# A change to a kernel

A Trainium2 kernel in raw Bass. Each change is traced through the code before it is run; then its result is given, and at the end why.

## The inputs

From the reference program:

~~~python
kernel_name = 'mk_xattn_ffn_d1_seqx_r2_5c1a54'
~~~

The reference program's inputs, by name, type and shape:

~~~text
x: float32 [2, 1024, 2048]
ctx_4096: float32 [2, 2048, 2048]
L0_xattn_x1_scale: float32 [1]
L0_xattn_x1_zp: float32 [1]
L0_xattn_x2_scale: float32 [1]
L0_xattn_x2_zp: float32 [1]
L0_ffn_w_gate: float32 [1024, 2048]
L0_ffn_s_wgate: float32 [1024]
L0_ffn_w_up: float32 [1024, 2048]
L0_ffn_s_wup: float32 [1024]
L0_ffn_w_down: float32 [2048, 1024]
L0_ffn_s_wdown: float32 [2048]
L0_ffn_inv_gate: float32 [2048]
L0_ffn_inv_up: float32 [2048]
L0_ffn_inv_inter: float32 [1024]
~~~

## The kernel

This version passes the check below. Parts that the changes do not touch are left out, as marked.

~~~python
import concourse.bass as bass
from concourse import mybir
from contextlib import ExitStack
EPS = 1e-5
QUANT_FLOOR = 1e-8
INV_QMAX = 1.0 / 127.0
LIMIT = 10.0
CENTRE = 128.0
EXPONENT = 0x7F800000
def build(nc, x, ctx_t, params, w_gu, sw_gu, w_dn, sw_dn, inv_gate, inv_up, inv_inter, out):
    fp32, fp16, bf16 = mybir.dt.float32, mybir.dt.float16, mybir.dt.bfloat16
    u8, i8, u32 = mybir.dt.uint8, mybir.dt.int8, mybir.dt.uint32
    ALU, ACT, AX = mybir.AluOpType, mybir.ActivationFunctionType, mybir.AxisListType
    B, M, D = x.shape
    I = inv_inter.shape[0]
    P = 128
    NT = B * M // P
    KT = D // P
    KI = I // P
    CW = 512
    NCH = D // CW
    KB = 1024
    G1 = NT * NCH
    QUADS = B * NCH * 4
    S2, S3 = G1, 2 * G1
    x_f = x.rearrange("b m d -> (b m) d")
    out_f = out.rearrange("b m d -> (b m) d")
    x2_d = nc.dram_tensor("x2_scratch", (NT * P, D), fp32).ap()
    qi_d = nc.dram_tensor("qi_scratch", (NT * P, I), fp16).ap()
    hb_d = nc.dram_tensor("h_scratch", (NT * P, D), bf16).ap()
    gate_d = nc.dram_tensor("gate_scratch", (NT * P, I), fp32).ap()
    with ExitStack() as stack:
        base = (nc.sbuf_base + 63) // 64 * 64
        def at(name, kb, shape, dt):
            return nc.alloc_sbuf_tensor_at(name, shape, dt, offset=base + int(kb * KB))
        def sem(name):
            return stack.enter_context(nc.semaphore(name))
        def unit_kb(u):
            return 8 * u
        raw = at("w_raw", 0, [P, 17, 4 * CW], fp32)
        wsl = at("w_slots", 0, [P, 17, 2, 4, CW], fp16)
        c0, c1, st0 = 136, 152, 168
        ctx_s = [at(f"ctx_slot{i}", kb, [P, KT, CW], fp16) for i, kb in enumerate((c0, c1, unit_kb(9), unit_kb(11)))]
        st_kb = (st0, unit_kb(15), unit_kb(16))
        stage = [at(f"ctx_stage{i}", kb, [P, 4, CW], fp32) for i, kb in enumerate(st_kb)]
        xa_kb = [unit_kb(u) for u in (14, 5, 6, 7)]
        xb_kb = [unit_kb(u) for u in range(4)]
        X = [at(f"x_tile{m}", kb, [P, D], fp32)
             for m, kb in enumerate(xa_kb + xb_kb + xa_kb + list(st_kb) + xa_kb[:1])]
        q1_kb = (unit_kb(13), 176, unit_kb(8), unit_kb(8) + 4, 180, unit_kb(13) + 4, unit_kb(4), unit_kb(4) + 4)
        q1T = [at(f"q1T{m}", q1_kb[m % 8 if m < 12 else (4, 5, 0, 1)[m - 12]], [P, KT, P], fp16) for m in range(NT)]
        xq = at("x_q16", 184, [P, D], fp16)
        xi8 = at("x_i8", 188, [P, D], i8)
        cu8 = at("ctx_u8", 190, [P, 2, 4, CW], u8)
        acc = at("ctx_colacc", 194, [P, 4, CW], fp16)
        colb = at("col_bias", 198, [P, 4, CW], fp32)
        xs = [at(f"x2_and_xs{i}", kb, [P, D], fp32) for i, kb in enumerate((c0, c1 + 8, c1))]
        invg_b = at("inv_gate_b", c0 + 8, [P, D], fp32)
        hbu = [at(f"h_again{s}", c0 + 8 + 4 * s, [P, D], bf16) for s in range(2)]
        invu_b = at("inv_up_b", c1, [P, D], fp32)
        qT = [at("qT_even", st0, [P, KT, P], fp16), at("qT_odd", st0 + 4, [P, KT, P], fp16)]
        invi_b = at("inv_inter_b", 176, [P, I], fp32)
        q16 = at("q_f16", 180, [P, D], fp16)
        hb = at("h_bf16", 184, [P, D], bf16)
        gg = at("gate_again", 184, [P, 2, CW], fp32)
        q8 = at("q_i8", 188, [P, D], i8)
        swgu_b = at("gate_up_scales_b", 190, [P, 4, CW], fp32)
        qi16 = [at("qi_f16_even", 190, [P, I], fp16), at("qi_f16_odd", 192, [P, I], fp16)]
        gu = at("gate_or_up", 198, [P, 2, CW], fp32)
        inter = at("inter", 202, [P, I], bf16)
        qi8 = at("qi_i8", 204, [P, I], i8)
        junk_early = at("abs_junk_early", 190, [P, 4 * CW], u8)
        junk_late = at("abs_junk_late", 176, [P, 4 * CW], u8)
        junk_down = at("abs_junk_down", unit_kb(16), [P, 4 * CW], u8)
        swd_b = at("down_scales_b", c0, [P, NCH, CW], fp32)
        qiT = [at(f"qiT{s}", (c0 + 8 if s < 4 else c1 - 8) + 2 * s, [P, KI, P], fp16) for s in range(8)]
        X2 = [at(f"x2_tile{s}", unit_kb(8 + s), [P, D], fp32) for s in range(8)]
        tmp = at("down_tmp", 180, [P, 2, CW], fp32)
        ones = at("ones", 206, [P, P], fp16)
        eye = at("identity", 206.25, [P, P], fp16)
        smalls = at("small_operands", 206.5, [P, 340], fp32)
        assert base + 207.828125 * KB <= nc.sbuf_usable_end
        used = [0]
        def small(n):
            used[0] += n
            assert used[0] <= 340
            return smalls[:, used[0] - n:used[0]]
        tcol, trow, tback, tspread = small(32), small(32), small(32), small(32)
        stats = small(NCH * 6)
# ... lines 90 to 100 left out
        tmax, tquad, tall = small(1), small(4), small(1)
        wsc, wisc = small(5), small(5)
        amax, amax_i, rq, rq_i = small(1), small(1), small(2), small(1)
        sx = small(4)
        si = small(NT)
        ps = stack.enter_context(nc.psum_tensor("ps", [P, 8, CW], fp32))
        params_in, scalars_ready, setup, const_ready = sem("params_in"), sem("scalars_ready"), sem("setup"), sem("const_ready")
        x_loaded = [sem(f"x_loaded{i}") for i in range(8)]
        x2_stored = [sem(f"x2_stored{i}") for i in range(8)]
        q1t_ready = [sem(f"q1t_ready{i}") for i in range(4)]
        pe_turned, turned_out = sem("pe_turned"), sem("turned_out")
        c_loaded = [sem(f"c_loaded{i}") for i in range(3)]
        c_quant, c_cast = sem("c_quant"), sem("c_cast")
        c3_quant, c3_cast = sem("c3_quant"), sem("c3_cast")
        acc_step, acc_ready, colsum_done, colbias_ready = sem("acc_step"), sem("acc_ready"), sem("colsum_done"), sem("colbias_ready")
        mv_ready, stats_ready, ln_ready = sem("mv_ready"), sem("stats_ready"), sem("ln_ready")
        x_quantised, xq_ready = sem("x_quantised"), sem("xq_ready")
        pe_done, evac_done, adj_done = sem("pe_done"), sem("evac_done"), sem("adj_done")
        pool_chain = sem("pool_chain")
        w_loaded = [sem(f"w_loaded{i}") for i in range(24)]
        abs_done, wmax_ready = sem("abs_done"), sem("wmax_ready")
        scale_step, wsc_ready, hi_done, lo_done = sem("scale_step"), sem("wsc_ready"), sem("hi_done"), sem("lo_done")
        swgu_in, swd_in, sw_scaled = sem("swgu_in"), sem("swd_in"), sem("sw_scaled")
        invg_in, invu_in, invi_in = sem("invg_in"), sem("invu_in"), sem("invi_in")
        x2_loaded = [sem(f"x2_loaded{i}") for i in range(3)]
        hb_ready, hb_stored, xs_ready = sem("hb_ready"), sem("hb_stored"), sem("xs_ready")
        hbu_loaded = [sem("hbu_loaded0"), sem("hbu_loaded1")]
        q_step, rq_ready, q8_written, q16_ready = sem("q_step"), sem("rq_ready"), sem("q8_written"), sem("q16_ready")
        qT_ready = [sem("qT_ready0"), sem("qT_ready1")]
        silu_done, gate_stored = sem("silu_done"), [sem("gate_stored0"), sem("gate_stored1")]
        gate_loaded = [sem("gate_loaded0"), sem("gate_loaded1")]
        inter_step, inter_made, rterm_ready = sem("inter_step"), sem("inter_made"), sem("rterm_ready")
        qi8_written, qi16_ready = sem("qi8_written"), sem("qi16_ready")
        qi_stored = [sem("qi_stored0"), sem("qi_stored1")]
        qiT_ready = [sem(f"qiT_ready{s}") for s in range(8)]
        x2r_loaded = [sem(f"x2r_loaded{s}") for s in range(8)]
        down_ready, res_done = sem("down_ready"), sem("res_done")
        out_stored = [sem(f"out_stored{s}") for s in range(8)]
# ... lines 139 to 148 left out
        JOBS = 2 * NT
        order3 = [(t, c) for t in range(NT) for c in range(NCH)]
        tile_end3 = [NCH * (t + 1) for t in range(NT)]
        def bank(e):
            return e % 5 if e < S2 else e % 8
        def bank_free(e):
            return max([p + 1 for p in range(max(0, e - 8), e) if bank(p) == bank(e)], default=0)
        DVE_ROUNDS, DVE_SMOOTHS = 3, 2
        def row_buffer(n):
            return n % 3 if n < NT - 1 else n % 2
        def row_buffer_free(n):
            if n < 3:
                return 0
            return n - 2 if n < NT - 1 else NT - 2 if n == NT - 1 else NT - 3 if n == NT else n - 1
        abs_at = {3: ((2, 0), (2, 1)), 4: ((2, 2), (2, 3)), 5: ((3, 0), (3, 1)), 6: ((3, 2), (3, 3)),
                  19: ((4, 0), (4, 1), (5, 0), (5, 1)), 21: ((6, 0), (6, 1), (7, 0), (7, 1))}
        scale_at = {7: 2, 20: 3, 22: 4}
        split_at = {8 + g: (2 + g // 4, g % 4) for g in range(8)}
        split_at.update({22 + g: (4 + g // 2, g % 2) for g in range(8)})
        group_of = (0, 1, 2, 2, 3, 3, 4, 4)
        group_granules = ((0, 4), (4, 8), (8, 16), (16, 20), (20, 24))
        quads_at = {0: (5,), 1: (6,), 2: (7, 8), 3: (9, 10), 4: (11, 12), 5: (13,), 6: (14,), 7: (15,)}
# ... lines 171 to 177 left out
        for g in range(G1 + 1):
            first = n
            while n < G1 and (g == G1 or n < g and n - first < 2 and bias_step[chunk_of[n]] < g):
                n += 1
            adjust_at.append(range(first, n))
        def plain(q):
            return q + 1 - (q + 1) // 4
        def granules(p):
            return 4 if p < 4 else 2
        def raw_unit(p, g):
            return 4 * p + g + 1 if p < 4 else 2 * (p - 4) + g
        def unit(p, g):
            return (raw_unit(p, g) - 1) % 17
        def granule_no(p, g):
            return 4 * p + g if p < 4 else 16 + 2 * (p - 4) + g
        block = stack.enter_context(nc.Block())
        @block.sync
        def _(sp):
            def load_x(m):
                if 4 <= m < 8:
                    sp.wait_ge(c_quant, plain((12, 13, 14, 14)[m - 4]))
                elif 8 <= m < 12:
                    sp.wait_ge(x2_stored[m % 8], stored(m - 8))
                elif m == 13:
                    sp.wait_ge(c3_cast, QUADS // 4)
                elif m in (12, 14):
                    sp.wait_ge(c_quant, plain(30 if m == 12 else 29))
                elif m == 15:
                    sp.wait_ge(x2_stored[0], stored(8))
                if m == 0:
                    sp.dma_start(X[0][:, 0:D // 2], x_f[0:P, 0:D // 2]).then_inc(x_loaded[0], 16)
                    return
                sp.dma_start(X[m][:, :], x_f[m * P:(m + 1) * P, :]).then_inc(x_loaded[m % 8], 16)
            def transpose_x(m):
                sp.wait_ge(xq_ready, m + 1)
                if m >= 12:
                    sp.wait_ge(pe_done, tile_end[(4, 5, 8, 9)[m - 12]])
                n = by_dma.index(m)
                sp.dma_start_transpose(q1T[m][:, :, :], xq[:, :]).then_inc(q1t_ready[n % 4], 16)
            def stored(m):
                return (16 if m < 8 else 32) + (48 if m % 8 < 4 else 0)
            def store_chunk(c):
                for m in range(4):
                    sp.wait_ge(adj_done, 4 * c + m + 1)
                    sp.dma_start(x2_d[m * P:(m + 1) * P, c * CW:(c + 1) * CW], X[m][:, c * CW:(c + 1) * CW])\
                      .then_inc(x2_stored[m], 16)
            def store_x2(m):
                sp.wait_ge(adj_done, tile_end[m])
                sp.dma_start(x2_d[m * P:(m + 1) * P, :], X[m][:, :]).then_inc(x2_stored[m % 8], 16)
            def load_w(p, g):
                src = w_gu[p, g] if p < 4 else w_dn[p - 4, g]
                sp.dma_start(raw[:, raw_unit(p, g), :], src).then_inc(w_loaded[granule_no(p, g)], 16)
            def load_x2(t):
                if t < 3:
                    sp.wait_ge(pe_done, chunk_end[4 + min(t, 1)])
                else:
                    sp.wait_ge(q8_written, row_buffer_free(t))
                sp.wait_ge(x2_stored[t % 8], stored(t))
                sp.dma_start(xs[row_buffer(t)][:, :], x2_d[t * P:(t + 1) * P, :]).then_inc(x2_loaded[row_buffer(t)], 16)
            def load_hb(n):
                t = n - NT
                sp.wait_ge(xs_ready, max(NT, n - 1))
                sp.wait_ge(hb_stored, 16 * (t + 1))
                sp.dma_start(hbu[n % 2][:, :], hb_d[t * P:(t + 1) * P, :]).then_inc(hbu_loaded[n % 2], 16)
            def transpose_q(n):
                sp.wait_ge(q16_ready, n + 1)
                if n < 2:
                    sp.wait_ge(x2_stored[12 % 8], 32)
                else:
                    sp.wait_ge(pe_done, S2 + 2 * (n - 2) + 2)
                sp.dma_start_transpose(qT[n % 2][:, :, :], q16[:, :]).then_inc(qT_ready[n % 2], 16)
            def load_gate(t, h):
                sp.wait_ge(gate_stored[h], 16 * (t + 1))
                if t == 0:
                    sp.wait_ge(xs_ready, NT)
                    sp.wait_ge(hb_stored, 16 * NT)
                else:
                    sp.wait_ge(inter_made, 2 * (t - 1) + h + 1)
                sp.dma_start(gg[:, h, :], gate_d[t * P:(t + 1) * P, h * CW:(h + 1) * CW]).then_inc(gate_loaded[h], 16)
            def store_qi(t):
                sp.wait_ge(qi16_ready, t + 1)
                sp.dma_start(qi_d[t * P:(t + 1) * P, :], qi16[t % 2][:, :]).then_inc(qi_stored[t % 2], 16)
            def fetch_qi(t):
                sp.wait_ge(qi_stored[t % 2], 16 * (t // 2 + 1))
                if t < 8:
                    sp.wait_ge(xs_ready, JOBS)
                else:
                    sp.wait_ge(pe_done, S3 + tile_end3[t - 8])
                sp.dma_start_transpose(qiT[t % 8][:, :, :], qi_d[t * P:(t + 1) * P, :]).then_inc(qiT_ready[t % 8], 16)
            def fetch_x2(t):
                if t < 8:
                    sp.wait_ge(pe_done, S2 + 2 * (JOBS - 1) + t // 4 + 1)
                else:
                    sp.wait_ge(out_stored[t % 8], 16)
                sp.dma_start(X2[t % 8][:, :], x2_d[t * P:(t + 1) * P, :]).then_inc(x2r_loaded[t % 8], 16)
# ... lines 273 to 324 left out
            for n in range(JOBS):
# ... lines 326 to 362 left out
                if NT <= n < NT + 4:
                    p = 4 + n - NT
                    sp.wait_ge(pe_done, S2 + JOBS)
                    load_w(p, 0)
                    load_w(p, 1)
                if n == JOBS - 3:
                    sp.wait_ge(q8_written, JOBS - 1)
                    sp.dma_start(swd_b.rearrange("p a b -> p (a b)"), sw_dn.partition_broadcast(P)).then_inc(swd_in, 16)
                if n == JOBS - 2:
# ... lines 372 to 386 left out
            for c in range(NCH):
                sp.wait_ge(res_done, tile_end3[fetch_last] - NCH + c + 1)
                sp.dma_start(out_f[fetch_last * P:(fetch_last + 1) * P, c * CW:(c + 1) * CW],
                             X2[fetch_last % 8][:, c * CW:(c + 1) * CW]).then_inc(out_stored[fetch_last % 8], 16)
            for s in range(7):
                sp.wait_ge(out_stored[s], 32)
            sp.wait_ge(out_stored[7], 16 + 16 * NCH)
        @block.scalar
        def _(act):
            act.preload_act_table(ACT.Silu)
            def load_quad(q):
                if q >= 3 and q % 4 == 2:
                    act.wait_ge(c3_quant, (q - 3) // 4 + 1)
                elif q >= 3:
                    act.wait_ge(c_quant, plain(q - 3))
                act.dma_start(stage[q % 3].rearrange("p a b -> p (a b)"), ctx_t[q]).then_inc(c_loaded[q % 3], 16)
            def cast_quad(q):
                j, kq = q // 4, q % 4
                if kq == 3:
                    act.wait_ge(c_loaded[q % 3], 16 * (q // 3 + 1))
                    act.wait_ge(c_cast, plain(q - 2))
                    nc.scalar.activation(cu8[:, q % 2, :, :], stage[q % 3][:, :, :], ACT.Identity, bias=qp[:, 3:4],
                                         scale=is2[:, 0:1]).then_inc(c3_quant, 1)
                    return
                act.wait_ge(c_quant, plain(q))
                for ahead in ((q + 2, q + 3) if kq == 0 and q else (q + 3,)):
                    if ahead < QUADS and (kq < 2 or ahead % 4 != 2):
                        load_quad(ahead)
                if j >= 4:
                    act.wait_ge(pe_done, chunk_end[j - 4])
                nc.scalar.activation(ctx_s[j % 4][:, 4 * kq:4 * kq + 4, :], cu8[:, q % 2, :, :], ACT.Copy,
                                     bias=-CENTRE).then_inc(c_cast, 1)
            def quantise_x(m):
                if m >= 4:
                    act.wait_ge(ln_ready, m + 1)
                    act.wait_ge(xq_ready, m)
                    nc.scalar.activation(xi8[:, :], X[m][:, :], ACT.Identity, bias=b1[:, m:m + 1],
                                         scale=a1[:, m:m + 1]).then_inc(x_quantised, 1)
                act.wait_ge(x_quantised, m + 1)
                if m - 1 in turned:
# ... lines 427 to 431 left out
            def col_bias(j):
                act.wait_ge(colsum_done, j + 1)
                if j >= 4:
                    act.wait_ge(adj_done, chunk_end[j - 4])
                nc.scalar.activation(colb[:, j % 4, :], ps[:, 7, :], ACT.Identity, bias=0.0,
                                     scale=cbs[:, 0:1]).then_inc(colbias_ready, 1)
            def w_abs(p, g):
                n = granule_no(p, g)
                act.wait_ge(w_loaded[n], 16)
                if n == 0:
                    act.wait_ge(c_cast, plain(QUADS - 1))
                elif n == 8:
                    act.wait_ge(pe_done, tile_end[15])
                elif n == 16:
                    act.wait_ge(lo_done, 32)
                if n:
                    act.wait_ge(abs_done, n)
                junk = junk_early if n < 8 else junk_late if n < 16 else junk_down
                nc.scalar.activation(junk[:, :], raw[:, raw_unit(p, g), :], ACT.Abs,
                                     accum_out=wsum[:, n:n + 1]).then_inc(abs_done, 1)
            def w_hi(p, g):
                n, u, s = 2 * granule_no(p, g), unit(p, g), group_of[p]
                act.wait_ge(wsc_ready, s + 1)
                if n == 0:
                    act.wait_ge(x2_stored[4], 16)
                elif n == 32:
                    act.wait_ge(abs_done, 24)
                hi = wsl[:, u, 0, :, :].rearrange("p a b -> p (a b)")
                for a in range(2):
                    if n:
                        act.wait_ge(lo_done, n)
                    nc.scalar.activation(hi[:, a * 2 * CW:(a + 1) * 2 * CW], raw[:, raw_unit(p, g), a * 2 * CW:(a + 1) * 2 * CW],
                                         ACT.Identity, bias=0.0, scale=wsc[:, s:s + 1]).then_inc(hi_done, 1)
            def h_bf16(t):
                act.wait_ge(ln_ready, NT + t + 1)
                if t == 0:
                    act.wait_ge(q1t_ready[3], 32)
                else:
                    act.wait_ge(xs_ready, t)
                    act.wait_ge(hb_stored, 16 * t)
                nc.scalar.activation(hb[:, :], xs[row_buffer(t)][:, :], ACT.Identity, bias=b2[:, t % 2:t % 2 + 1],
                                     scale=a2[:, t % 2:t % 2 + 1]).then_inc(hb_ready, 1)
                act.wait_ge(hb_ready, t + 1)
                act.dma_start(hb_d[t * P:(t + 1) * P, :], hb[:, :]).then_inc(hb_stored, 16)
            def round_q(n):
                act.wait_ge(rq_ready, n + 1)
                act.wait_ge(q16_ready, n)
                nc.scalar.activation(q8[:, :], xs[row_buffer(n)][:, :], ACT.Identity, bias=0.0,
                                     scale=rq[:, n % 2:n % 2 + 1]).then_inc(q8_written, 1)
            def cast_q(n):
                act.wait_ge(q8_written, n + 1)
                if n:
                    act.wait_ge(qT_ready[(n - 1) % 2], 16 * ((n - 1) // 2 + 1))
                else:
                    act.wait_ge(pe_done, tile_end[12])
                nc.scalar.activation(q16[:, :], q8[:, :], ACT.Copy).then_inc(q16_ready, 1)
            def silu(n, h):
                act.wait_ge(evac_done, S2 + 2 * n + h + 1)
                nc.scalar.activation(gu[:, h, :], gu[:, h, :], ACT.Silu).then_inc(silu_done, 1)
                act.wait_ge(silu_done, 2 * n + h + 1)
                act.dma_start(gate_d[n * P:(n + 1) * P, h * CW:(h + 1) * CW], gu[:, h, :]).then_inc(gate_stored[h], 16)
            def cast_qi(t):
                act.wait_ge(qi8_written, t + 1)
                if t >= 2:
                    act.wait_ge(qi_stored[t % 2], 16 * (t // 2))
                nc.scalar.activation(qi16[t % 2][:, :], qi8[:, :], ACT.Copy).then_inc(qi16_ready, 1)
# ... lines 498 to 556 left out
        def _(pool):
            steps = [0]
            def link(ins):
                steps[0] += 1
                ins.then_inc(pool_chain, 1)
                pool.wait_ge(pool_chain, steps[0])
            link(nc.gpsimd.memset(ones[:, :], 1.0))
            nc.gpsimd.affine_select(eye[:, :], ones[:, :], [[-1, P]], ALU.is_equal, 0.0, base=0,
                                    channel_multiplier=1).then_inc(const_ready, 1)
            link(nc.gpsimd.memset(nhalf, -0.5))
            def ln1_scalars(m):
                pool.wait_ge(mv_ready, m + 1)
                mean, var = mv1[:, 2 * m:2 * m + 1], mv1[:, 2 * m + 1:2 * m + 2]
                link(nc.gpsimd.tensor_scalar(ptmp, var, EPS, 1.0, ALU.add, ALU.mult))
                link(nc.gpsimd.tensor_tensor(ptmp, ptmp, nhalf, ALU.pow))
                link(nc.gpsimd.tensor_scalar(a1[:, m:m + 1], ptmp, is1[:, 0:1], 1.0, ALU.mult, ALU.mult))
                link(nc.gpsimd.tensor_tensor(pneg, mean, a1[:, m:m + 1], ALU.mult))
                nc.gpsimd.tensor_scalar(b1[:, m:m + 1], pneg, -1.0, z1c[:, 0:1], ALU.mult, ALU.add).then_inc(ln_ready, 1)
            def ln2_scalars(t):
                s = t % 2
                pool.wait_ge(mv_ready, NT + t + 1)
                pool.wait_ge(ln_ready, NT + t)
                mean, var = mv2[:, 2 * s:2 * s + 1], mv2[:, 2 * s + 1:2 * s + 2]
                link(nc.gpsimd.tensor_scalar(ptmp, var, EPS, 1.0, ALU.add, ALU.mult))
                link(nc.gpsimd.tensor_tensor(a2[:, s:s + 1], ptmp, nhalf, ALU.pow))
                link(nc.gpsimd.tensor_tensor(pneg, mean, a2[:, s:s + 1], ALU.mult))
                nc.gpsimd.tensor_scalar(b2[:, s:s + 1], pneg, -1.0, 0.0, ALU.mult, ALU.add).then_inc(ln_ready, 1)
            def smooth(n):
                if n < NT:
                    pool.wait_ge(hb_ready, n + 1)
                    if n == DVE_SMOOTHS:
                        pool.wait_ge(invg_in, 16)
                        pool.wait_ge(xs_ready, n)
                    src, row = hb, invg_b
                else:
                    pool.wait_ge(hbu_loaded[n % 2], 16 * ((n - NT) // 2 + 1))
                    pool.wait_ge(q8_written, row_buffer_free(n))
                    if n == NT:
                        pool.wait_ge(invu_in, 16)
                    src, row = hbu[n % 2], invu_b
                nc.gpsimd.tensor_tensor(xs[row_buffer(n)][:, :], src[:, :], row[:, :], ALU.mult).then_inc(xs_ready, 1)
            def adjust(g):
                (m, c), j = groups[g], chunk_of[g]
                pool.wait_ge(evac_done, g + 1)
                pool.wait_ge(colbias_ready, j + 1)
                part = X[m][:, c * CW:(c + 1) * CW]
                nc.gpsimd.tensor_tensor(part, part, colb[:, j % 4, :], ALU.add).then_inc(adj_done, 1)
            def cast_last_quad(j):
                q = 4 * j + 3
                pool.wait_ge(c3_quant, j + 1)
                if j >= 4:
                    pool.wait_ge(pe_done, chunk_end[j - 4])
                nc.gpsimd.tensor_scalar(ctx_s[j % 4][:, 12:16, :], cu8[:, q % 2, :, :], -CENTRE, 1.0, ALU.add,
                                        ALU.mult).then_inc(c3_cast, 1)
            pool.wait_ge(scalars_ready, 1)
            for m in range(3):
                ln1_scalars(m)
            cast_last_quad(0)
            ln1_scalars(3)
            for g in range(G1):
                for q in quads_at.get(g, ()):
                    if q % 4 == 3:
                        cast_last_quad(q // 4)
                if g in stats_at:
                    ln1_scalars(stats_at[g])
                if g == 57:
                    ln2_scalars(0)
                if g == 61:
                    ln2_scalars(1)
                for n in adjust_at[g]:
                    adjust(n)
            for n in adjust_at[G1]:
                adjust(n)
            for n in range(DVE_SMOOTHS, JOBS):
                if n < NT:
                    ln2_scalars(n)
                smooth(n)
        @block.vector
        def _(dve):
            n_setup, n_q, n_inter, n_scale = [0], [0], [0], [0]
            def link(ins, semaphore, count):
                count[0] += 1
                ins.then_inc(semaphore, 1)
                dve.wait_ge(semaphore, count[0])
            def cast_done(q):
                if q % 4 == 3:
                    dve.wait_ge(c3_cast, q // 4 + 1)
                else:
                    dve.wait_ge(c_cast, plain(q))
            def quant_quad(q):
                if q % 4 == 3:
                    return
                dve.wait_ge(c_loaded[q % 3], 16 * (q // 3 + 1))
                if q >= 2:
                    cast_done(q - 2)
                nc.vector.tensor_scalar(cu8[:, q % 2, :, :], stage[q % 3][:, :, :], is2[:, 0:1], qp[:, 3:4],
                                        ALU.mult, ALU.add).then_inc(c_quant, 1)
            def turn_out(m):
                for half in range(2):
                    n = 2 * turned.index(m) + half
                    dve.wait_ge(pe_turned, n + 1)
                    nc.vector.tensor_copy(q1T[m][:, 8 * half:8 * half + 8, :].rearrange("p a b -> p (a b)"),
                                          ps[:, 5 + half, :].bitcast(fp16)).then_inc(turned_out, 1)
            def col_add(q):
                j, kq = q // 4, q % 4
                cast_done(q)
                part = ctx_s[j % 4][:, 4 * kq:4 * kq + 4, :]
                if kq == 1:
                    if j >= 1:
                        dve.wait_ge(colsum_done, j)
                    ins = nc.vector.tensor_tensor(acc[:, :, :], ctx_s[j % 4][:, 0:4, :], part, ALU.add)
                else:
                    dve.wait_ge(acc_step, 2 * j + kq - 1)
                    ins = nc.vector.tensor_tensor(acc[:, :, :], acc[:, :, :], part, ALU.add)
                ins.then_inc(acc_ready if kq == 3 else acc_step, 1)
            def row_stats(src, mv, n):
                if n >= 1:
                    dve.wait_ge(mv_ready, n)
                for c in range(NCH):
                    ins = nc.vector.bn_stats(stats[:, 6 * c:6 * c + 6], src[:, c * CW:(c + 1) * CW])
                ins.then_inc(stats_ready, 1)
                dve.wait_ge(stats_ready, n + 1)
                nc.vector.bn_aggr(mv, stats).then_inc(mv_ready, 1)
            def quantise_x(m):
                dve.wait_ge(ln_ready, m + 1)
                if m >= 1:
                    dve.wait_ge(xq_ready, m)
                nc.vector.tensor_scalar(xi8[:, :], X[m][:, :], a1[:, m:m + 1], b1[:, m:m + 1], ALU.mult,
                                        ALU.add).then_inc(x_quantised, 1)
            def ln1_stats(m):
                dve.wait_ge(x_loaded[m % 8], 16 * (m // 8 + 1 + (m % 8 == 0)))
                row_stats(X[m], mv1[:, 2 * m:2 * m + 2], m)
            def ln2_stats(t):
                dve.wait_ge(x2_loaded[row_buffer(t)], 16 * (t // 3 + 1))
                if t >= 2:
                    dve.wait_ge(ln_ready, NT + t - 1)
                row_stats(xs[row_buffer(t)], mv2[:, t % 2 * 2:t % 2 * 2 + 2], NT + t)
            def evacuate(g):
                m, c = groups[g]
                dve.wait_ge(pe_done, g + 1)
                part = X[m][:, c * CW:(c + 1) * CW]
                nc.vector.scalar_tensor_tensor(part, ps[:, bank(g), :], s12[:, 0:1], part,
                                               ALU.mult, ALU.add).then_inc(evac_done, 1)
            def w_scale(s):
                first, end = group_granules[s]
                power = wsc[:, s:s + 1]
                dve.wait_ge(abs_done, end)
                nc.vector.tensor_reduce(tcol[:, 0:1], wsum[:, first:end], AX.X, ALU.max).then_inc(wmax_ready, 1)
                dve.wait_ge(wmax_ready, s + 1)
                link(nc.vector.transpose(trow, tcol), scale_step, n_scale)
                link(nc.vector.tensor_reduce(tmax, trow, AX.X, ALU.max), scale_step, n_scale)
                for b in range(3):
                    nc.vector.tensor_copy(tquad[0:1, b:b + 1], tmax[32 * b:32 * b + 1, 0:1])
                link(nc.vector.tensor_copy(tquad[0:1, 3:4], tmax[96:97, 0:1]), scale_step, n_scale)
                one = tall[0:1, 0:1]
                link(nc.vector.tensor_reduce(one, tquad[0:1, 0:4], AX.X, ALU.max), scale_step, n_scale)
                link(nc.vector.tensor_scalar(one, one, 1e-30, None, ALU.max), scale_step, n_scale)
                link(nc.vector.tensor_scalar(one.bitcast(u32), one.bitcast(u32), EXPONENT, EXPONENT,
                                             ALU.bitwise_and, ALU.bitwise_xor), scale_step, n_scale)
                link(nc.vector.tensor_scalar(one, one, 8192.0, None, ALU.mult), scale_step, n_scale)
                for b in range(3):
                    nc.vector.tensor_copy(tback[32 * b:32 * b + 1, 0:32], one.to_broadcast([1, 32]))
                link(nc.vector.tensor_copy(tback[96:97, 0:32], one.to_broadcast([1, 32])), scale_step, n_scale)
                link(nc.vector.transpose(tspread, tback), scale_step, n_scale)
                nc.vector.tensor_copy(power, tspread[:, 0:1]).then_inc(wsc_ready, 1)
                dve.wait_ge(wsc_ready, s + 1)
                link(nc.vector.reciprocal(wisc[:, s:s + 1], power), scale_step, n_scale)
            def sw_scale(p):
                dve.wait_ge(swgu_in if p < 4 else swd_in, 16)
                row = swgu_b[:, p, :] if p < 4 else swd_b[:, p - 4, :]
                nc.vector.tensor_scalar(row, row, wisc[:, group_of[p]:group_of[p] + 1], None, ALU.mult).then_inc(sw_scaled, 1)
            def w_lo(p, g):
                n, u, s = 2 * granule_no(p, g), unit(p, g), group_of[p]
                hi, lo = (wsl[:, u, hl, :, :].rearrange("p a b -> p (a b)") for hl in range(2))
                for a in range(2):
                    cols = slice(a * 2 * CW, (a + 1) * 2 * CW)
                    dve.wait_ge(hi_done, n + a + 1)
                    if n + a:
                        dve.wait_ge(lo_done, n + a)
                    nc.vector.scalar_tensor_tensor(lo[:, cols], raw[:, raw_unit(p, g), cols], wsc[:, s:s + 1], hi[:, cols],
                                                   ALU.mult, ALU.subtract).then_inc(lo_done, 1)
            def smooth(n):
                dve.wait_ge(hb_ready, n + 1)
                if n == 0:
                    dve.wait_ge(invg_in, 16)
                nc.vector.tensor_tensor(xs[row_buffer(n)][:, :], hb[:, :], invg_b[:, :], ALU.mult).then_inc(xs_ready, 1)
            def quantise(n):
                dve.wait_ge(xs_ready, n + 1)
                if n:
                    dve.wait_ge(rq_ready, n)
                link(nc.vector.tensor_reduce(amax, xs[row_buffer(n)][:, :], AX.X, ALU.max, apply_absolute_value=True), q_step, n_q)
                link(nc.vector.tensor_scalar(amax, amax, INV_QMAX, QUANT_FLOOR, ALU.mult, ALU.max), q_step, n_q)
                if n >= 4:
                    dve.wait_ge(evac_done, S2 + 2 * (n - 4) + 2)
                nc.vector.tensor_copy(sx[:, n % 4:n % 4 + 1], amax)
# ... lines 752 to 754 left out
                if n < DVE_ROUNDS:
                    dve.wait_ge(rq_ready, n + 1)
                    if n:
                        dve.wait_ge(q16_ready, n)
                    else:
                        dve.wait_ge(xq_ready, NT)
                    nc.vector.tensor_scalar(q8[:, :], xs[row_buffer(n)][:, :], rq[:, n % 2:n % 2 + 1], None,
                                            ALU.mult).then_inc(q8_written, 1)
            def evac(n, h):
# ... lines 764 to 768 left out
                elif n <= NT:
                    dve.wait_ge(gate_stored[h], 16 * n)
                else:
                    dve.wait_ge(qi8_written, n - NT)
                nc.vector.scalar_tensor_tensor(gu[:, h, :], ps[:, bank(S2 + i), :], sx[:, n % 4:n % 4 + 1],
                                               swgu_b[:, p, :], ALU.mult, ALU.mult).then_inc(evac_done, 1)
                if n >= NT:
                    t, part = n - NT, inter[:, h * CW:(h + 1) * CW]
                    dve.wait_ge(evac_done, S2 + i + 1)
                    dve.wait_ge(gate_loaded[h], 16 * (t + 1))
# ... lines 779 to 795 left out
            def down(i):
# ... lines 797 to 799 left out
                if i == 0:
                    dve.wait_ge(qT_ready[(JOBS - 1) % 2], 16 * NT)
                if i >= 2:
                    dve.wait_ge(res_done, i - 1)
# ... lines 804 to 836 left out
            for g in range(G1):
# ... lines 838 to 855 left out
                if 45 <= g < 49:
                    w_lo(0, g - 45)
                if g == 55:
                    w_scale(1)
                if 56 <= g < 59:
                    w_lo(1, g - 56)
                if g == 57:
                    ln2_stats(0)
# ... lines 864 to 868 left out
                if g == 62:
                    w_lo(1, 3)
                if g == 63:
                    sw_scale(0)
# ... lines 873 to 877 left out
            for n in range(JOBS):
                t = n - NT
                if n:
                    evac(n - 1, 1)
                if n == 0:
                    evac(0, 0)
                    ln2_stats(3)
                if n + 2 < JOBS:
                    quantise(n + 2)
                if t >= 1:
                    quant_inter(t - 1)
                if n:
                    evac(n, 0)
                if n + 4 < NT:
                    ln2_stats(n + 4)
                if n in scale_at:
                    w_scale(scale_at[n])
                if n in split_at:
                    w_lo(*split_at[n])
                if n == NT - 2:
                    sw_scale(2)
                    sw_scale(3)
                if n == JOBS - 1:
                    for p in range(4, 8):
                        sw_scale(p)
            evac(JOBS - 1, 1)
            quant_inter(NT - 1)
            dve.wait_ge(rterm_ready, 1)
            for i in range(G1):
                down(i)
        @block.tensor
        def _(pe):
            def col_sum(j):
                if j:
                    pe.wait_ge(colbias_ready, j)
                if j < 3:
                    pe.wait_ge(acc_ready, j + 1)
                    parts = [acc[:, q, :] for q in range(4)]
                else:
                    pe.wait_ge(c_cast, 3 * j + 3)
                    pe.wait_ge(c3_cast, j + 1)
# ... lines 919 to 922 left out
            def turn(m):
                pe.wait_ge(xq_ready, m + 1)
                for half in range(2):
                    n = 2 * turned.index(m) + half
                    if n >= 2:
                        pe.wait_ge(turned_out, n - 1)
                    bank_half = ps[:, 5 + half, :].bitcast(fp16)
                    for k in range(8):
                        last = nc.tensor.transpose(bank_half[:, k * P:(k + 1) * P],
                                                   xq[:, (8 * half + k) * P:(8 * half + k + 1) * P], eye[:, :])
                    last.then_inc(pe_turned, 1)
            pe.wait_ge(const_ready, 1)
            turn(turn_at[-1])
            for g in range(G1):
                (m, c), j = groups[g], chunk_of[g]
                if m in turned:
                    pe.wait_ge(turned_out, 2 * turned.index(m) + 2)
                else:
                    n = by_dma.index(m)
                    pe.wait_ge(q1t_ready[n % 4], 16 * (n // 4 + 1))
                if bank_free(g):
                    pe.wait_ge(evac_done, bank_free(g))
                for k in range(KT):
# ... lines 946 to 949 left out
                    last = nc.tensor.matmul(ps[:, bank(g), :], q1T[m][:, k, :], ctx_s[j % 4][:, k, :],
                                            start=(k == 0), stop=(k == KT - 1))
                    if k == 7 and g in turn_at:
                        turn(turn_at[g])
                last.then_inc(pe_done, 1)
                if g in colsum_after:
                    col_sum(colsum_after[g])
            for i in range(2 * JOBS):
                n = i // 2
                p = n // NT * 2 + i % 2
                pe.wait_ge(lo_done, 8 * (p + 1))
                pe.wait_ge(qT_ready[n % 2], 16 * (n // 2 + 1))
                pe.wait_ge(evac_done, bank_free(S2 + i))
# ... lines 963 to 965 left out
                    pe.wait_ge(colbias_ready, B * NCH)
                for k in range(KT):
                    for hl in range(2):
                        last = nc.tensor.matmul(ps[:, bank(S2 + i), :], qT[n % 2][:, k, :],
                                                wsl[:, unit(p, k // 4), hl, k % 4, :],
                                                start=(k == 0 and hl == 0), stop=(k == KT - 1 and hl == 1))
                last.then_inc(pe_done, 1)
            for i in range(G1):
                t, c = order3[i]
                pe.wait_ge(lo_done, 32 + 4 * (c + 1))
                pe.wait_ge(qiT_ready[t % 8], 16 * (t // 8 + 1))
                pe.wait_ge(evac_done, bank_free(S3 + i))
                for k in range(KI):
                    for hl in range(2):
                        last = nc.tensor.matmul(ps[:, bank(S3 + i), :], qiT[t % 8][:, k, :],
                                                wsl[:, unit(4 + c, k // 4), hl, k % 4, :],
                                                start=(k == 0 and hl == 0), stop=(k == KI - 1 and hl == 1))
                last.then_inc(pe_done, 1)
def kernel(**inputs):
    import numpy as _np
    import concourse.bacc as _bacc
    from concourse import mybir as _mybir
    from concourse.bass_utils import run_bass_kernel_spmd as _run
    def given(name):
        return _np.asarray(inputs[name])
    ctx = given("ctx_4096")
    ctx_t = ctx.reshape(2, 4, 4, 128, 4, 512).transpose(0, 4, 1, 3, 2, 5).reshape(32, 128, 2048)
    gate, up = (given(f"L0_ffn_w_{n}").reshape(2, 512, 4, 4, 128).transpose(0, 2, 4, 3, 1) for n in ("gate", "up"))
    w_gu = _np.stack([gate[0], gate[1], up[0], up[1]]).reshape(4, 4, 128, 2048)
    s_gate, s_up = (given(f"L0_ffn_s_w{n}").reshape(2, 512) for n in ("gate", "up"))
    sw_gu = _np.stack([s_gate[0], s_gate[1], s_up[0], s_up[1]]).reshape(2048)
    w_dn = given("L0_ffn_w_down").reshape(4, 512, 2, 4, 128).transpose(0, 2, 4, 3, 1).reshape(4, 2, 128, 2048)
    params = _np.concatenate([given(f"L0_xattn_{n}").reshape(1) for n in ("x1_scale", "x1_zp", "x2_scale", "x2_zp")])
    laid_out = {"x": given("x"), "ctx": ctx_t, "params": params, "w_gu": w_gu, "sw_gu": sw_gu, "w_dn": w_dn,
                "sw_dn": given("L0_ffn_s_wdown"), "inv_gate": given("L0_ffn_inv_gate"),
                "inv_up": given("L0_ffn_inv_up"), "inv_inter": given("L0_ffn_inv_inter")}
    nc = _bacc.Bacc("TRN2", target_bir_lowering=False, num_devices=1)
    arrays, args = {}, []
    for name, a in laid_out.items():
        a = _np.ascontiguousarray(a)
        arrays[f"in_{name}"] = a
        args.append(nc.dram_tensor(f"in_{name}", a.shape, _mybir.dt.from_np(a.dtype), kind="ExternalInput").ap())
    out = nc.dram_tensor("out_x", inputs["x"].shape, _mybir.dt.float32, kind="ExternalOutput").ap()
    build(nc, *args, out)
    r = _run(nc, [arrays], core_ids=[0])
    return r.results[0]["out_x"]
~~~

## The check

Each version is built for the chip and then run in the instruction-level simulator with its race detector on. The run must end, and the outputs must be finite and agree with the reference within bounds. A version can fail by a data race, a semaphore race, a deadlock, NaN or inf, wrong values, a read of memory that it has not written, or a refusal by the build. The simulator fills memory that was never written with NaN and refuses most reads of bytes that still belong to an earlier tile. The race detector takes semaphore waits and drains, with what follows from them, as order. Queue order serves between TensorE's matmuls and transposes, except in the row-tile case below; on another engine it does not order a compute instruction's write after an earlier compute instruction's read, whatever the distance. It also counts as data races, when nothing orders them, two engines on one PSUM bank and 32-partition quadrant, reads included; two matmuls from different row tiles of one tiling mode into one bank and quadrant; and two Pool instructions in which different Q7 cores both read or both write the same 16 partitions, the cores being counted from each operand's start partition. A wait on an engine's compute instruction covers its earlier compute instructions. Most reads of SBUF or PSUM bytes last written under another tensor's name are refused, padding included.

## Change 1, to the kernel above

~~~diff
--- before.py
+++ after.py
@@ -39,6 +39,8 @@
             return 8 * u
         raw = at("w_raw", 0, [P, 17, 4 * CW], fp32)
         wsl = at("w_slots", 0, [P, 17, 2, 4, CW], fp16)
+        dn_raw = [at(f"w_down_raw{i}", unit_kb(i), [P, 4 * CW], fp32) for i in range(8)]
+        dn_split = [at(f"w_down_split{i}", unit_kb((i + 16) % 17), [P, 2, 4 * CW], fp16) for i in range(8)]
         c0, c1, st0 = 136, 152, 168
         ctx_s = [at(f"ctx_slot{i}", kb, [P, KT, CW], fp16) for i, kb in enumerate((c0, c1, unit_kb(9), unit_kb(11)))]
         st_kb = (st0, unit_kb(15), unit_kb(16))
@@ -120,6 +122,7 @@
         w_loaded = [sem(f"w_loaded{i}") for i in range(24)]
         abs_done, wmax_ready = sem("abs_done"), sem("wmax_ready")
         scale_step, wsc_ready, hi_done, lo_done = sem("scale_step"), sem("wsc_ready"), sem("hi_done"), sem("lo_done")
+        scaled = sem("scaled")
         swgu_in, swd_in, sw_scaled = sem("swgu_in"), sem("swd_in"), sem("sw_scaled")
         invg_in, invu_in, invi_in = sem("invg_in"), sem("invu_in"), sem("invi_in")
         x2_loaded = [sem(f"x2_loaded{i}") for i in range(3)]
@@ -190,6 +193,12 @@
             return (raw_unit(p, g) - 1) % 17
         def granule_no(p, g):
             return 4 * p + g if p < 4 else 16 + 2 * (p - 4) + g
+        def raw_granule(p, g):
+            return raw[:, raw_unit(p, g), :] if p < 4 else dn_raw[raw_unit(p, g)][:, :]
+        def split_granule(p, g, hl):
+            if p < 4:
+                return wsl[:, unit(p, g), hl, :, :].rearrange("p a b -> p (a b)")
+            return dn_split[raw_unit(p, g)][:, hl, :]
         block = stack.enter_context(nc.Block())
         @block.sync
         def _(sp):
@@ -226,7 +235,7 @@
                 sp.dma_start(x2_d[m * P:(m + 1) * P, :], X[m][:, :]).then_inc(x2_stored[m % 8], 16)
             def load_w(p, g):
                 src = w_gu[p, g] if p < 4 else w_dn[p - 4, g]
-                sp.dma_start(raw[:, raw_unit(p, g), :], src).then_inc(w_loaded[granule_no(p, g)], 16)
+                sp.dma_start(raw_granule(p, g), src).then_inc(w_loaded[granule_no(p, g)], 16)
             def load_x2(t):
                 if t < 3:
                     sp.wait_ge(pe_done, chunk_end[4 + min(t, 1)])
@@ -447,21 +456,25 @@
                 if n:
                     act.wait_ge(abs_done, n)
                 junk = junk_early if n < 8 else junk_late if n < 16 else junk_down
-                nc.scalar.activation(junk[:, :], raw[:, raw_unit(p, g), :], ACT.Abs,
+                nc.scalar.activation(junk[:, :], raw_granule(p, g), ACT.Abs,
                                      accum_out=wsum[:, n:n + 1]).then_inc(abs_done, 1)
             def w_hi(p, g):
-                n, u, s = 2 * granule_no(p, g), unit(p, g), group_of[p]
+                n, s = 2 * granule_no(p, g), group_of[p]
                 act.wait_ge(wsc_ready, s + 1)
                 if n == 0:
                     act.wait_ge(x2_stored[4], 16)
                 elif n == 32:
                     act.wait_ge(abs_done, 24)
-                hi = wsl[:, u, 0, :, :].rearrange("p a b -> p (a b)")
+                hi = split_granule(p, g, 0)
                 for a in range(2):
                     if n:
                         act.wait_ge(lo_done, n)
-                    nc.scalar.activation(hi[:, a * 2 * CW:(a + 1) * 2 * CW], raw[:, raw_unit(p, g), a * 2 * CW:(a + 1) * 2 * CW],
+                    nc.scalar.activation(hi[:, a * 2 * CW:(a + 1) * 2 * CW], raw_granule(p, g)[:, a * 2 * CW:(a + 1) * 2 * CW],
                                          ACT.Identity, bias=0.0, scale=wsc[:, s:s + 1]).then_inc(hi_done, 1)
+                if p >= 4:
+                    act.wait_ge(hi_done, n + 2)
+                    src = raw_granule(p, g)
+                    nc.scalar.activation(src, src, ACT.Identity, bias=0.0, scale=wsc[:, s:s + 1]).then_inc(scaled, 1)
             def h_bf16(t):
                 act.wait_ge(ln_ready, NT + t + 1)
                 if t == 0:
@@ -608,6 +621,14 @@
                     pool.wait_ge(pe_done, chunk_end[j - 4])
                 nc.gpsimd.tensor_scalar(ctx_s[j % 4][:, 12:16, :], cu8[:, q % 2, :, :], -CENTRE, 1.0, ALU.add,
                                         ALU.mult).then_inc(c3_cast, 1)
+            def w_lo(p, g):
+                n, i = 2 * granule_no(p, g), raw_unit(p, g)
+                pool.wait_ge(scaled, granule_no(p, g) - 15)
+                for a in range(2):
+                    cols = slice(a * 2 * CW, (a + 1) * 2 * CW)
+                    pool.wait_ge(lo_done, n + a)
+                    nc.gpsimd.tensor_tensor(dn_split[i][:, 1, cols], dn_raw[i][:, cols], dn_split[i][:, 0, cols],
+                                            ALU.subtract).then_inc(lo_done, 1)
             pool.wait_ge(scalars_ready, 1)
             for m in range(3):
                 ln1_scalars(m)
@@ -631,6 +652,9 @@
                 if n < NT:
                     ln2_scalars(n)
                 smooth(n)
+                if n - 3 in split_at and n - 3 > NT:
+                    w_lo(*split_at[n - 3])
+            w_lo(*split_at[JOBS - 3])
         @block.vector
         def _(dve):
             n_setup, n_q, n_inter, n_scale = [0], [0], [0], [0]
@@ -726,14 +750,14 @@
                 row = swgu_b[:, p, :] if p < 4 else swd_b[:, p - 4, :]
                 nc.vector.tensor_scalar(row, row, wisc[:, group_of[p]:group_of[p] + 1], None, ALU.mult).then_inc(sw_scaled, 1)
             def w_lo(p, g):
-                n, u, s = 2 * granule_no(p, g), unit(p, g), group_of[p]
-                hi, lo = (wsl[:, u, hl, :, :].rearrange("p a b -> p (a b)") for hl in range(2))
+                n, s = 2 * granule_no(p, g), group_of[p]
+                hi, lo = split_granule(p, g, 0), split_granule(p, g, 1)
                 for a in range(2):
                     cols = slice(a * 2 * CW, (a + 1) * 2 * CW)
                     dve.wait_ge(hi_done, n + a + 1)
                     if n + a:
                         dve.wait_ge(lo_done, n + a)
-                    nc.vector.scalar_tensor_tensor(lo[:, cols], raw[:, raw_unit(p, g), cols], wsc[:, s:s + 1], hi[:, cols],
+                    nc.vector.scalar_tensor_tensor(lo[:, cols], raw_granule(p, g)[:, cols], wsc[:, s:s + 1], hi[:, cols],
                                                    ALU.mult, ALU.subtract).then_inc(lo_done, 1)
             def smooth(n):
                 dve.wait_ge(hb_ready, n + 1)
@@ -892,7 +916,7 @@
                     ln2_stats(n + 4)
                 if n in scale_at:
                     w_scale(scale_at[n])
-                if n in split_at:
+                if n in split_at and n < NT:
                     w_lo(*split_at[n])
                 if n == NT - 2:
                     sw_scale(2)
@@ -978,7 +1002,7 @@
                 for k in range(KI):
                     for hl in range(2):
                         last = nc.tensor.matmul(ps[:, bank(S3 + i), :], qiT[t % 8][:, k, :],
-                                                wsl[:, unit(4 + c, k // 4), hl, k % 4, :],
+                                                split_granule(4 + c, k // 4, hl)[:, k % 4 * CW:(k % 4 + 1) * CW],
                                                 start=(k == 0 and hl == 0), stop=(k == KI - 1 and hl == 1))
                 last.then_inc(pe_done, 1)
 def kernel(**inputs):
~~~

### Trace

1. Hunks in order.
- Allocation: `dn_raw[i]` at `unit_kb(i)`, 8 KiB each; `dn_split[i]` at `unit_kb((i + 16) % 17)`, 8 KiB each; both lie over `raw`/`wsl`.
- One new semaphore, `scaled`.
- Helpers `raw_granule` and `split_granule` choose the tensor by p.
- `load_w` writes `raw_granule`.
- `w_abs` and `w_hi` use the helpers; for p >= 4, `w_hi` adds an in-place scaling of the raw granule that increments `scaled`.
- Pool gains a `w_lo` that subtracts, incrementing `lo_done`.
- Pool's job loop calls it three jobs late, with one call after the loop.
- The Vector `w_lo` uses the helpers and is called only for `n < NT`.
- The down matmul reads `split_granule`.

2. Addresses. For p >= 4, `raw_unit` is 2*(p-4)+g, so 0..7. Old raw bytes started at 8*u KiB; `dn_raw[i]` starts at 8*i KiB, the same bytes. Old `unit` was (i-1)%17, and (i+16)%17 equals it: i=0 gives 16, i=1 gives 0, i=7 gives 6. A [P, 2, 2048] fp16 tile is 8192 bytes, and unit 16 ends at 136 KiB, which is `c0`. The footprint does not grow.

3. Do the four down weight blocks overwrite live gate or up weights? Gate blocks p=0,1 use split units 0..7, up blocks 8..15. `load_w` for p >= 4 follows `sp.wait_ge(pe_done, S2 + JOBS)`. JOBS=32 gate products are i=0..31 with n=i//2 up to 15, which is every gate job. Units 0..7 are therefore finished. Unit 16 held the raw granule of p=3, g=3 and then `junk_down`; `act.wait_ge(lo_done, 32)` precedes the first junk write and `act.wait_ge(abs_done, 24)` precedes the first `dn_split[0]` write. `X2` takes units 8..15 only. No overlap remains live.

4. Names. The DMA writes `dn_raw[i]`; `w_abs`, `w_hi`, the scaling and Pool's `w_lo` all read it as `dn_raw[i]`. `w_hi` writes all of `dn_split[i][:, 0, :]` in two halves of 1024, and Pool writes `[:, 1, :]` likewise. The matmul reads `dn_split[raw_unit(4+c, k//4)]` with k 0..7, so k//4 is 0 or 1, and 512 columns from k%4*512. Every byte was written under that name. For p < 4 all stay `raw` and `wsl`. No read crosses names.

5. The shifting overlap: `dn_split[i]` covers `dn_raw[i-1]`. Can the high half of granule i destroy raw data still needed by Pool? For granule number 17 (i=1), n=34, and `act.wait_ge(lo_done, n)` precedes each half. lo_done 34 means dve's 32 plus both Pool halves of granule 16. Pool has by then finished reading `dn_raw[0]`. For i=7, n=46: granules 16..22 are finished. For i=0, n=32, it is the Vector engine's earlier work. All loads are complete too, since abs_done 24 follows all w_loaded waits. Closed by that wait.

6. In-place scaling. `act.wait_ge(hi_done, n + 2)` comes before `activation(src, src, ...)`. Before granule 16 hi_done is 32; its two halves make 34 = n+2. So the reads of src by the high halves are finished before src is rewritten. The abs reads were waited at abs_done 24. Source and destination coincide exactly. Nothing later needs the unscaled value: `w_abs` is over, and `wsc` came from it already.

7. Pool's wait: `scaled >= granule_no - 15`, so 1 for granule 16 and 8 for granule 23. The scaling instruction comes after the hi writes, whose completion was waited, so `dn_split[i][:, 0]` is also visible. `lo_done >= n + a` orders each half after the one before. Increments from Vector end at 32 (16 granules, two each), and Pool's first waits for 32, so no threshold can be met by different increments. Final count is 48, and the tensor engine's last wait is 32+16 = 48. For c=0 it waits 36, both granules of p=4. The hi half is covered through Pool's `scaled` wait.

8. Legality and values. Pool subtracts fp32 and fp16 SBUF tiles into fp16, no PSUM; both instructions begin at partition 0 with 128 partitions, so each core stays on its own 16. The Trainium skill says GPSIMD may do such elementwise work, only more slowly. `wsc` has its mantissa masked by `EXPONENT` and is multiplied by 8192, hence a power of two; raw*wsc in fp32 is exact and the difference equals the old fused form. The skill describes ACTIVATE as scale*in+bias in one fused fp32 step, and Identity adds no error beyond it.

9. Call schedule. With NT=16, `split_at` holds 8..15 for p=2,3 and 22..29 for p=4..7. Vector's `n < NT` retains 8..15. Pool at n=25..31 calls split_at[22..28], then split_at[29] after the loop. All eight granules once, in order. The test `n - 3 > NT` rejects 8..15.

10. Deadlock? Act's loop is in lines left out, so its position of `w_hi` is not shown. The printed dependencies: `smooth(n+2)` waits q8_written n+1, i.e. `round_q(n)`; Pool then runs lo for split_at[n-1]. Vector's pass n needs `smooth(n+2)`, which comes before that lo, and pass n+1 needs `smooth(n+3)`, which comes after it. For n=25: lo for 24 waits for act's hi of job 24, which waits lo for 23, run after `smooth(26)`, earlier on Pool. The hi of job 24 may therefore depend on Vector pass 25 without closing a cycle. The old code already required that hi by the end of Vector pass 24. The three-job lag thus leaves slack. At the end, hi for 29 waits lo for 28, after `smooth(31)`; that needs `round_q(29)` and `load_hb(31)`, which waits xs_ready 30. No circle appears.

11. Waits removed from Vector: hi_done and lo_done for p >= 4 in jobs 22..29. Did any other Vector access lean on them? `rq[:, n%2]`: `quantise(n)` waits xs_ready n+1, from `smooth(n)`, which waited q8_written n-1, so `round_q(n-2)` is complete. `gu` waits qi8_written; `tmp` over `q16` waits `qT_ready` 16*NT; `swd_b` waits swd_in. The hidden parts of `quant_inter` and `down` cannot be judged. The tensor engine also loses Vector knowledge through lo_done, but its banks wait `evac_done` explicitly and qiT has its own `qiT_ready`.

12. The riskiest new access is the high-half write of granule i over `dn_raw[i-1]`, which Pool now reads; `act.wait_ge(lo_done, n)` closes it. The other risk is the hidden Act order for a cycle, which the lag makes unlikely. No printed line shows a fault, so the forecast is that the version will pass.

Verdict before the run: it passes the check (chance of passing: 86 in 100).

### Result

The version passed the check. It also gave the right result on a Trainium2 chip.

## Why change 1 passed

A near version read memory that it had not written, or went out of bounds:

~~~text
RuntimeError: Attempt to read data for sbuf tensor w_down_raw0_51 (id: 8) accessed memory that's potentially conflicting with
  - w_raw_49 (line 35, 
~~~

From that version to this one (the hunks that bear on the fault; 3 others are left out):

~~~diff
--- before.py
+++ after.py
@@ -194,4 +194,10 @@
         def granule_no(p, g):
             return 4 * p + g if p < 4 else 16 + 2 * (p - 4) + g
+        def raw_granule(p, g):
+            return raw[:, raw_unit(p, g), :] if p < 4 else dn_raw[raw_unit(p, g)][:, :]
+        def split_granule(p, g, hl):
+            if p < 4:
+                return wsl[:, unit(p, g), hl, :, :].rearrange("p a b -> p (a b)")
+            return dn_split[raw_unit(p, g)][:, hl, :]
         block = stack.enter_context(nc.Block())
         @block.sync
@@ -230,5 +236,5 @@
             def load_w(p, g):
                 src = w_gu[p, g] if p < 4 else w_dn[p - 4, g]
-                sp.dma_start(raw[:, raw_unit(p, g), :], src).then_inc(w_loaded[granule_no(p, g)], 16)
+                sp.dma_start(raw_granule(p, g), src).then_inc(w_loaded[granule_no(p, g)], 16)
             def load_x2(t):
                 if t < 3:
@@ -460,13 +466,13 @@
                 elif n == 32:
                     act.wait_ge(abs_done, 24)
-                hi = wsl[:, u, 0, :, :].rearrange("p a b -> p (a b)")
+                hi = split_granule(p, g, 0)
                 for a in range(2):
                     if n:
                         act.wait_ge(lo_done, n)
-                    nc.scalar.activation(hi[:, a * 2 * CW:(a + 1) * 2 * CW], raw[:, raw_unit(p, g), a * 2 * CW:(a + 1) * 2 * CW],
+                    nc.scalar.activation(hi[:, a * 2 * CW:(a + 1) * 2 * CW], raw_granule(p, g)[:, a * 2 * CW:(a + 1) * 2 * CW],
                                          ACT.Identity, bias=0.0, scale=wsc[:, s:s + 1]).then_inc(hi_done, 1)
                 if p >= 4:
                     act.wait_ge(hi_done, n + 2)
-                    src = raw[:, raw_unit(p, g), :]
+                    src = raw_granule(p, g)
                     nc.scalar.activation(src, src, ACT.Identity, bias=0.0, scale=wsc[:, s:s + 1]).then_inc(scaled, 1)
             def h_bf16(t):
@@ -745,6 +751,6 @@
                 nc.vector.tensor_scalar(row, row, wisc[:, group_of[p]:group_of[p] + 1], None, ALU.mult).then_inc(sw_scaled, 1)
             def w_lo(p, g):
-                n, u, s = 2 * granule_no(p, g), unit(p, g), group_of[p]
-                hi, lo = (wsl[:, u, hl, :, :].rearrange("p a b -> p (a b)") for hl in range(2))
+                n, s = 2 * granule_no(p, g), group_of[p]
+                hi, lo = split_granule(p, g, 0), split_granule(p, g, 1)
                 for a in range(2):
                     cols = slice(a * 2 * CW, (a + 1) * 2 * CW)
~~~

The likeliest break was naming. Pool's new `w_lo` reads `dn_raw[i]` and the high half of `dn_split[i]`, views laid over `raw` and `wsl`. The check refuses most reads of bytes last written under another tensor's name.

In the near version the printed load, high half and scaling kept the old names. `load_w` filled `raw[:, raw_unit(p, g), :]`, and the scaling wrote `src = raw[:, raw_unit(p, g), :]` in place. The message names `w_down_raw0_51` as the tensor read and `w_raw_49` as conflicting. It is cut off and names no instruction, but Pool's subtract is the only printed reader of `dn_raw` there, and the scaling is the last writer of those bytes.

Here `raw_granule` gives `dn_raw[raw_unit(p, g)][:, :]` to the load and the scaling for p >= 4. `split_granule` does the same for the high half that `w_hi` writes, and for the matmul's operand, whose low half Pool writes as `dn_split`.

The rule comes from the check and the message, not a skill page. The addresses are identical, so it is a rule about names; no run of the near version on a chip is shown.

Order holds too: `dn_split[i]` covers `dn_raw[i-1]`, and `act.wait_ge(lo_done, n)` holds the high-half write of granule 17 until lo_done is 34, after Pool's two reads of granule 16.

The trace in hindsight. The forecast was right. Step 4 decided it: it follows the load, abs, high half, scaling, Pool's subtract and the matmul under one name each, which is exactly where the near version failed. Step 5 closes the other real risk, recounted as 34 for granule 17 and 46 for granule 23.

In step 8, "Identity adds no error beyond it" goes further than the skill pages, which give identity a table budget of 1 ULP; the pass shows only agreement within bounds.

Step 10 rests on Act's left-out loop order and step 11 on left-out parts of `quant_inter` and `down`. The pass settles both for the simulator, where no deadlock or race was reported; on the chip the right result is known.

To carry over. When a change lays new tensor names over bytes already in use and moves one reader to them, check that the load, every in-place rewrite and every other reader use the same name, since this check refuses bytes last written under another. Then check the waits where the shifted views overlap.
